# A change to a kernel

A Trainium2 kernel in raw Bass. Each change is traced through the code before it is run; then its result is given, and at the end why.

## The inputs

From the reference program:

~~~python
kernel_name = 'mk_gnn_preln_d1_gnn_r8_00ccca'
_drawn_inputs = setup_inputs
def setup_inputs(seed: int=0):
    np.random.seed(seed)
    _w = jnp.asarray
    def _rec_inputs():
        import jax
        import jax.numpy as jnp
        _gk = jax.random.key(seed)
        x = -0.0003713 + 1 * jax.random.normal(jax.random.fold_in(_gk, 1), (6250, 256), jnp.float32)
        _s = jax.random.randint(jax.random.fold_in(_gk, 2), (50000,), 0, 6250, jnp.int32)
        _d = jax.random.randint(jax.random.fold_in(_gk, 3), (50000,), 0, 6250, jnp.int32)
        _loop = jnp.arange(6250, dtype=jnp.int32)
        src = jnp.concatenate([_s, _d, _loop])
        dst = jnp.concatenate([_d, _s, _loop])
        _o = jnp.argsort(dst, stable=True)
        src = src[_o]
        dst = dst[_o]
        edge_attr_64 = -9.77346e-05 + 0.999888 * jax.random.normal(jax.random.fold_in(_gk, 12), (106250, 64), jnp.float32)
        return (x, src, dst, edge_attr_64)
    x, src, dst, edge_attr_64 = _rec_inputs()
    def _L0_gnn_setup():
        import jax, jax.numpy as jnp
        import numpy as np
        ALPHA = 0.2
        key = jax.random.key(seed)
        ks = jax.random.split(key, 6)
        N, E, F_IN, F_OUT, E_DIM = (6250, 100000, 256, 256, 64)
        h = jax.random.normal(ks[0], (N, F_IN), dtype=jnp.float32)
        e_feat = jax.random.normal(ks[1], (E, E_DIM), dtype=jnp.float32)
        W = jax.random.normal(ks[2], (F_OUT, F_IN), dtype=jnp.float32) * (1.0 / np.sqrt(F_IN))
        A = jax.random.normal(ks[3], (1, 2 * F_OUT + E_DIM), dtype=jnp.float32) * 0.05
        src = jax.random.randint(ks[4], (E,), 0, N, dtype=jnp.int32)
        dst = jax.random.randint(ks[5], (E,), 0, N, dtype=jnp.int32)
        return {'h': h, 'e_feat': e_feat, 'W': W, 'A': A, 'src': src, 'dst': dst}
    _L0_gnn_all = _L0_gnn_setup()
    _L0_gnn_in = {k: v for k, v in _L0_gnn_all.items() if k in ('W', 'A')}
    del _L0_gnn_all
    return {'x': x, 'src': src, 'dst': dst, 'edge_attr_64': edge_attr_64, 'L0_gnn_W': _L0_gnn_in['W'], 'L0_gnn_A': _L0_gnn_in['A']}
def setup_inputs(seed=0):
    import zlib
    import numpy as np
    out = dict(_drawn_inputs(seed))
    spreads = {}
    factors = {}
    for name, (base, spread) in spreads.items():
        noise = np.random.default_rng([zlib.crc32(name.encode()), seed]).standard_normal(out[name].shape)
        drawn = base * np.exp(spread * noise) if base else spread * noise
        out[name] = jnp.asarray(drawn.astype(out[name].dtype))
    for name, factor in factors.items():
        out[name] = (out[name] * factor).astype(out[name].dtype)
    return out
~~~

## The kernel

This version passes the check below. Parts that the changes do not touch are left out, as marked.

~~~python
from contextlib import ExitStack
import concourse.bass as bass
from concourse import mybir
from concourse.alu_op_type import AluOpType as ALU
ACT = mybir.ActivationFunctionType
F32 = mybir.dt.float32
BF16 = mybir.dt.bfloat16
I32 = mybir.dt.int32
I16 = mybir.dt.int16
AX = mybir.AxisListType
SLOPE = 0.2
EPS = 1e-5
BIG = 2.0 ** 100
TINY = 1e-30
UNROLL = 4
HALO = 64
SHARED = 6
PAD_NODE = 10 ** 6
def on_row(table, index_column):
    return dict(in_=table, in_offset=bass.IndirectOffsetOnAxis(ap=index_column, axis=0), out_offset=None)
class Step:
    def __init__(self, c, i=None):
        self.c, self.i = c, i
    def times(self, m, add=0):
        rest = m * self.c + add
        if self.i is None:
            return rest
        assert rest >= 0, "a wait's value stays above zero"
        return UNROLL * m * self.i + rest
    def turns(self, n, d=0):
        rest = (self.c + d) // n
        return rest if self.i is None else UNROLL // n * self.i + rest
    def plus(self, d):
        return Step(self.c + d, self.i)
def wait(engine, semaphore, value):
    if not isinstance(value, int) or value > 0:
        engine.wait_ge(semaphore, value)
def gnn_kernel(nc, x, src, dst, edge_attr, W, A, out):
    N, F = x.shape
    E, FE = edge_attr.shape
    WN = CH = 125
    NW, NC = N // WN, E // CH
    assert N == NW * WN and E == NC * CH and F == 256
    KF = F // 128
    ONE, S, ROW = F, F + 1, F + 2
# ... lines 46 to 53 left out
    G = NC // NW
    NB = NW + 1
    FRONT = 192
    PADDED = FRONT + CH * (NB * G - 2) + CH + HALO
# ... lines 58 to 66 left out
    dst16_pad = nc.dram_tensor("dst16_pad", (NB * G * CH,), I16).ap()
    table = nc.dram_tensor("node_table", (N, ROW), F32).ap()
    state = nc.dram_tensor("node_state", (N, ST), F32).ap()
    with ExitStack() as top:
        def sb(name, shape, dt, where=top):
            return where.enter_context(nc.sbuf_tensor(name, shape, dt))
        def ps(name, shape, where=top):
            return where.enter_context(nc.psum_tensor(name, shape, F32))
        def sem(name, where=top):
            return where.enter_context(nc.semaphore(name))
        x_all = sb("x_all", [WN, NW, F], F32)
        d_all = sb("d_all", [WN, NW], F32)
        d3 = sb("d3", [WN, NW + 3, 3], BF16)
        node_id = sb("node_id", [WN, NW + 3], F32)
        iota = sb("iota", [CH, 3 * WN], F32)
        src_all = sb("src_all", [CH, NC], I32)
        rel_all = sb("rel_all", [CH, NB * G], F32)
        flag = sb("flag", [1, 1], I32)
        ae_bc = sb("ae_bc", [WN, FE], F32)
        WT = sb("WT", [128, KF, F], F32)
        ident = sb("ident", [128, 128], F32)
        with ExitStack() as ctx:
# ... lines 89 to 106 left out
            first_node = sb("first_node", [CH, NB, G], I32, ctx)
# ... lines 108 to 172 left out
            def steps(engine, one):
                for k in range(NS):
                    one(Step(k))
            with nc.Block() as block:
                @block.sync
                def _(sp):
# ... lines 179 to 188 left out
                    for p, n in ((0, FRONT_P), (FRONT_P, CH - 1 - FRONT_P)):
                        sp.dma_start(line[p:p + n, :], bass.AP(tensor=dst.tensor, offset=dst.offset + EP * p,
# ... lines 191 to 215 left out
                def _(pool):
# ... lines 217 to 224 left out
                    nc.gpsimd.iota(first_node[:], pattern=[[WN, NB], [0, G]], base=0,
# ... lines 226 to 229 left out
                    nc.gpsimd.tensor_copy(node_id[:], node_i[:]).then_inc(iotas, 1)
# ... lines 231 to 234 left out
                    def one(k):
                        h = k.c % NH
                        for j, (t0, t1, ready, value) in enumerate((
# ... lines 238 to 242 left out
                            pool.dma_start(table_tiles[:, bass.ds(k.times(NT, t0), t1 - t0), :],
                                           hs[:, h, t0:t1, :]).then_inc(table_out[h][j], 16)
                    one(Step(0))
# ... lines 246 to 252 left out
                    for k in range(1, NS):
                        one(Step(k))
# ... lines 255 to 259 left out
                def _(pe):
# ... lines 261 to 314 left out
                    for k in range(NS):
                        if k == 2:
                            turn_rows()
                        one(Step(k))
# ... lines 319 to 321 left out
                def _(act):
# ... lines 323 to 331 left out
                    def relu(k, j):
# ... lines 333 to 337 left out
                        nc.scalar.activation(hs[:, k.c % NH, j, 0:F], x_all[:, bass.ds(k.times(NT, j), 1), :]
                                             .rearrange("p a f -> p (a f)"), ACT.Relu,
                                             bias=shift[:, h, j:j + 1], scale=rstd[:, h, j:j + 1]).then_inc(h_made, 1)
# ... lines 341 to 344 left out
                    def one(k):
                        for j in range(2, 8):
# ... lines 347 to 349 left out
                            if j == 7 and k.c + 1 < NS:
                                root(k.plus(1))
# ... lines 352 to 354 left out
                        if k.c + 1 < NS:
                            relu(k.plus(1), 0)
                            relu(k.plus(1), 1)
                        wait(act, dots_done, k.times(1, 1))
                        nc.scalar.copy(hs[:, k.c % NH, 0:ON_PE, S], dots_ps[:, :, 0]).then_inc(s_kept, 1)
                        nc.scalar.copy(d_all[:, bass.ds(k.times(NT), ON_PE)], dots_ps[:, :, 1]).then_inc(dots_free, 1)
# ... lines 361 to 364 left out
                    root(Step(0))
                    act.wait_ge(hs_set, 1)
                    relu(Step(0), 0)
                    relu(Step(0), 1)
# ... lines 369 to 377 left out
                def _(dve):
# ... lines 379 to 387 left out
                    def edges():
# ... lines 389 to 391 left out
                        for q in range(2):
                            dve.wait_ge(rows_turned, 3 + q)
                            cols = slice(1 + 5 * RB * q, 1 + 5 * RB * (q + 1))
# ... lines 395 to 399 left out
                        for n, (what, op) in enumerate((
                                (rel[:, 1:NB, 0], ALU.min), (rel[:, 0:NW, SHARED + 1], ALU.min),
# ... lines 402 to 410 left out
                    def normal(k, dots_of=None):
# ... lines 412 to 415 left out
                        for j in range(NT):
                            if j % GRP == 0:
                                wait(dve, x_in[h][j // GRP], 32 * k.turns(2, 2))
                            nc.vector.bn_stats(stats[:, j, :], x_all[:, bass.ds(k.times(NT, j), 1), :]
# ... lines 420 to 453 left out
                        scale = link(lambda: nc.vector.scalar_tensor_tensor(
                            out=rstd[:, h], in0=nt["step"][:], scalar=1.5, in1=nt["inv"][:], op0=ALU.add, op1=ALU.mult))
                        between(5)
                        reads(scale)
# ... lines 458 to 460 left out
                        assert n[0] == links
                    nc.vector.memset(line[96:CH, EP:EP + HALO], PAD_NODE).then_inc(line_set, 1)
                    nc.vector.memset(hs[:, :, :, ONE], 1.0).then_inc(hs_set, 1)
                    nc.vector.memset(ones[:], 1.0).then_inc(ones_made, 1)
                    nc.vector.memset(d3[:], 0.0).then_inc(split, 1)
                    nc.vector.memset(rel_all[:], -float(PAD_NODE)).then_inc(rows_kept, 1)
                    normal(Step(0))
                    dve.wait_ge(uv_summed, 1)
                    nc.vector.tensor_copy(uv_col[:].rearrange("p f s -> p (f s)"), uv_ps).then_inc(uv_kept, 1)
                    dve.wait_ge(uv_bc_summed, 1)
                    nc.vector.tensor_copy(uv_bc[:], uv_bc_ps[:]).then_inc(uv_bc_kept, 1)
                    dve.wait_ge(uv_bc_kept, 1)
                    def one(k):
                        wait(dve, dots_moved, k.times(1, 1))
                        if k.c + 1 < NS:
                            normal(k.plus(1), k)
                        for n in range(6 if k.c + 1 < NS else 0, 2 * ON_DVE):
                            dot(k, n // 2, n % 2)
                        wait(dve, dots_made, k.times(2 * ON_DVE, 2 * ON_DVE))
                        nc.vector.tensor_copy(d_all[:, bass.ds(k.times(NT, ON_PE), ON_DVE)],
                                              dots[:]).then_inc(dots_moved, 1)
                    dve.sem_inc(dots_moved, 1)
                    for k in range(NS):
                        if k == NS - 1:
                            edges()
                        one(Step(k))
                    dve.wait_ge(dots_free, NS + 1)
                    dve.wait_ge(dots_moved, NS + 1)
                    dve.wait_ge(bad_turned, 1)
                    nc.vector.tensor_reduce(bad_row[:, 0:1], bad_ps, AX.X, ALU.max).then_inc(bads, 1)
                    dve.wait_ge(bads, 4)
                    nc.vector.tensor_scalar(flag[:], bad_row[:, 0:1], 0.0, None, ALU.is_gt).then_inc(bads, 1)
                    high, mid, low_part = (d3[:, 1:NW + 1, k] for k in range(3))
                    for n, ins in enumerate((
                            lambda: nc.vector.tensor_copy(high, d_all[:]),
                            lambda: nc.vector.tensor_tensor(rest[:, 0], d_all[:], high, ALU.subtract),
                            lambda: nc.vector.tensor_copy(mid, rest[:, 0]),
                            lambda: nc.vector.tensor_tensor(rest[:, 1], rest[:, 0], mid, ALU.subtract),
                            lambda: nc.vector.tensor_copy(low_part, rest[:, 1]))):
                        dve.wait_ge(split, n + 1)
                        ins().then_inc(split, 1)
        shared = dict(locals())
        sorted_path(nc, shared)
        general_path(nc, shared)
def sorted_path(nc, g):
    x_all, d3, node_id, iota, ae_bc, WT, ident = (g[k] for k in (
        "x_all", "d3", "node_id", "iota", "ae_bc", "WT", "ident"))
    src_all, rel_all, flag = (g[k] for k in ("src_all", "rel_all", "flag"))
    table, dst_pad, dst16_pad = (g[k] for k in ("table", "dst_pad", "dst16_pad"))
    FRONT_P = g["FRONT_P"]
    edge_attr, out = (g[k] for k in ("edge_attr", "out"))
    WN, CH, NW, NC, NB, G, F, FE, KF, ROW, S, FRONT = (g[k] for k in (
        "WN", "CH", "NW", "NC", "NB", "G", "F", "FE", "KF", "ROW", "S", "FRONT"))
    GE = G * CH
    WIDE = CH + 2 * HALO
    LEFT, RIGHT = SHARED + 1, SHARED - 1
    chunk_list = ([(-1, G - RIGHT + b) for b in range(RIGHT)] + [(0, b) for b in range(G)]
                  + [(1, b) for b in range(LEFT)])
    PER_WINDOW = len(chunk_list)
    parts = [range(0, 6), range(6, 12), range(12, 17), range(17, 22), range(22, PER_WINDOW)]
    EARLY = 4
    assert RIGHT + G == 22
    def in_window(w, n):
        kb, b = chunk_list[n]
        if w.i is not None:
            return True
        return 0 <= G * (w.c + kb) - 1 + b < NC
    with ExitStack() as ctx:
        def sb(name, shape, dt):
            return ctx.enter_context(nc.sbuf_tensor(name, shape, dt))
        def ps(name, shape):
            return ctx.enter_context(nc.psum_tensor(name, shape, F32))
        def sem(name):
            return ctx.enter_context(nc.semaphore(name))
        FULL = 128
        rows = sb("gathered_rows", [FULL, UNROLL, G, ROW], F32)
        index = sb("index", [FULL, UNROLL, G], I32)
        ef = sb("ef", [CH, 2, G, FE], F32)
        ef_a = sb("ef_a", [CH, G, FE], F32)
        ee = sb("ee", [CH, 2, G], F32)
# ... lines 541 to 547 stand in the diff
        cut = sb("cut", [G, 2, WIDE - 1], F32)
        fwd = sb("fwd", [G, WIDE], F32)
        bwd = sb("bwd", [G, WIDE], F32)
        top = sb("top", [G, CH], F32)
        both = sb("both", [CH, 2, G], F32)
        leaky = sb("leaky", [CH, 2, G], F32)
        below = sb("below", [CH, G], F32)
        ex = sb("ex", [CH, 2, G], F32)
        rel = sb("rel", [CH, 2, G], F32)
        wts = sb("wts", [CH, PER_WINDOW, WN], F32)
        den = sb("den", [WN, 2], F32)
        agg = sb("agg", [WN, F], F32)
        aggT = sb("aggT", [128, KF, WN], F32)
        o = sb("o", [WN, 2, F], F32)
        acc = ps("acc", [WN, 2, 512])
        z_ps = ps("z_ps", [WN, F])
        aggT_ps = ps("aggT_ps", [128, KF, WN])
        d_ps = ps("d_ps", [CH, 2, 512])
        turn_bank = ps("turn_bank", [CH, 512])
        three_ps = turn_bank[0:G, 0:3 * CH]
        wide_ps = three_ps[:, CH - HALO:2 * CH + HALO]
        top_ps = turn_bank[:, 3 * CH:3 * CH + G]
        ae_ps = ps("ae_ps", [CH, FE])
        loaded = [sem(f"loaded{h}") for h in range(2)]
        prepared = sem("prepared")
        index_made = sem("index_made")
        index_cleared = sem("index_cleared")
        gathered = [sem(f"gathered{s}") for s in range(UNROLL)]
        slot_free = sem("slot_free")
        ef_a_made = sem("ef_a_made")
        ee_made = sem("ee_made")
        ae_kept = sem("ae_kept")
        r_cleared = sem("r_cleared")
# ... lines 581 to 586 stand in the diff
        fall_made = sem("fall_made")
        scanned = sem("scanned")
        top_made = sem("top_made")
        top_turned = sem("top_turned")
        near_made = sem("near_made")
        both_made = sem("both_made")
        leaky_made = sem("leaky_made")
        below_made = sem("below_made")
        ex_made = sem("ex_made")
        rel_kept = sem("rel_kept")
        wts_made = sem("wts_made")
        wts_used = sem("wts_used")
        den_made = sem("den_made")
        agg_made = sem("agg_made")
        agg_turned = sem("agg_turned")
        aggT_kept = sem("aggT_kept")
        z_made = sem("z_made")
        o_made = sem("o_made")
        stored = [sem(f"stored{h}") for h in range(2)]
        pool_at = sem("pool_at")
        pe_at = sem("pe_at")
        def steps(engine, one):
            turns = (NW - 2) // UNROLL - 1
            for c in range(UNROLL):
                one(Step(c))
            with engine.Fori(0, turns) as i:
                for c in range(UNROLL):
                    one(Step(UNROLL + c, i))
            for c in range(UNROLL + UNROLL * turns, NW + 2):
                one(Step(c))
        def has(k, d, n):
            return k.i is not None or 0 <= k.c + d < n
        def if_sorted(engine, body):
            bad = engine.value_load(flag[0:1, 0:1], min_val=0, max_val=1)
            with engine.If(bad == 0):
                body()
            with engine.Else():
                engine.nop()
        with nc.Block() as block:
            @block.sync
            def _(sp):
                def load(k):
                    h = k.c % 2
                    edges = k.times(GE)
                    wait(sp, prepared, k.times(1, -1))
                    if has(k, 0, NW):
                        for p, n in ((0, FRONT_P), (FRONT_P, CH - FRONT_P)):
                            sp.dma_start(ef[p:p + n, h], edge_attr[bass.ds(edges, GE), :].rearrange(
                                "(g p) c -> p g c", p=CH)[p:p + n]).then_inc(loaded[h], 16)
                    sp.dma_start(dst_bc[:, h], dst16_pad[bass.ds(edges, GE)].partition_broadcast(128)
                                 ).then_inc(loaded[h], 16)
                    sp.dma_start(dst_wide[:, h], wide_rows(dst_pad, k)).then_inc(loaded[h], 16)
                def wide_rows(padded, k):
                    at = padded[bass.ds(k.times(GE, FRONT - CH - HALO), (G - 1) * CH + WIDE)]
                    return bass.AP(tensor=at.tensor, offset=at.offset, ap=[[CH, G], [1, WIDE]])
                def one(k):
                    h = k.c % 2
                    if has(k, 2, NB):
                        load(k.plus(2))
                    if has(k, -2, NW):
                        w = k.plus(-2)
                        wait(sp, o_made, k.times(1, -1))
                        for p, n in ((0, FRONT_P), (FRONT_P, WN - FRONT_P)):
                            sp.dma_start(out[bass.ds(w.times(WN, p), n), :], o[p:p + n, h]).then_inc(stored[h], 16)
                def body():
                    load(Step(0))
                    load(Step(1))
                    steps(sp, one)
                    sp.wait_ge(stored[0], 32 * ((NW + 1) // 2))
                    sp.wait_ge(stored[1], 32 * (NW // 2))
                if_sorted(sp, body)
            @block.gpsimd
            def _(pool):
                def one(k):
                    s = k.c % UNROLL
                    if not has(k, 0, NW):
                        return
                    wait(pool, slot_free, k.times(1, 1))
                    wait(pool, index_made, k.times(1, 1))
                    pool.sem_inc(pool_at, 1)
                    for j in range(G):
                        pool.indirect_dma_start(out=rows[:, s, j, :],
                                                **on_row(table, index[:, s, j:j + 1])).then_inc(gathered[s], 16)
                def body():
                    nc.gpsimd.memset(index[:], 0).then_inc(index_cleared, 1)
                    pool.sem_inc(slot_free, UNROLL)
                    steps(pool, one)
                if_sorted(pool, body)
            @block.tensor
# ... lines 676 to 682 stand in the diff
                        hot = [(is_dst[:, CH * b:CH * b + CH], 1)]
                        if b < LEFT:
                            hot.append((is_dst[:, GE + CH * b:GE + CH * b + CH], 0))
                        if b >= G - RIGHT:
                            at = GE + CH * (LEFT + b - (G - RIGHT))
                            hot.append((is_dst[:, at:at + CH], 2))
                        for n, (one_hot, w) in enumerate(hot):
                            mm = nc.tensor.matmul(d_ps[:, h, 3 * b:3 * b + 3], one_hot, d3_now[:, h, w, :],
                                                  start=(n == 0), stop=(n == len(hot) - 1))
                    mm.then_inc(d_summed, 1)
                def sums(w, part):
                    mine = [n for n in parts[part] if in_window(w, n)]
                    if mine:
                        wait(pe, wts_made, w.times(5, part))
                    first = next(n for n in range(PER_WINDOW) if in_window(w, n))
                    last = max(n for n in range(PER_WINDOW) if in_window(w, n))
                    for n in mine:
                        kb, b = chunk_list[n]
                        chunk = G * (w.c + kb) - 1 + b
                        mm = nc.tensor.matmul(acc[:, w.c % 2, 0:F + 1], wts[:, n, :],
                                              rows[0:CH, chunk // G % UNROLL, chunk % G, 0:F + 1],
                                              start=(n == first), stop=(n == last))
                    if mine:
                        mm.then_inc(wts_used, 1)
                    if part == 0 and mine:
                        pe.wait_ge(wts_used, w.times(5, 0))
                        pe.sem_inc(slot_free, 1)
                def wide(k):
                    h = k.c % 2
                    if has(k, 0, NW):
                        wait(pe, r_made, k.times(1, 1))
                    wait(pe, r_passed, k.times(1))
                    wait(pe, both_made, k.times(1))
                    for n in range(3):
                        mm = nc.tensor.transpose(three_ps[:, CH * n:CH * n + CH], r[:, h, n:n + G], ident[0:CH, 0:CH])
                    mm.then_inc(wide_turned, 1)
                def turn_agg(k):
                    wait(pe, agg_made, k.times(1, 1))
                    wait(pe, aggT_kept, k.times(1))
                    for c in range(KF):
                        mm = nc.tensor.transpose(aggT_ps[:, c, :], agg[:, 128 * c:128 * c + 128], ident[0:WN, 0:WN])
                    mm.then_inc(agg_turned, 1)
                def outer(k):
                    wait(pe, aggT_kept, k.times(1, 1))
                    wait(pe, o_made, k.times(1))
                    for c in range(KF):
                        mm = nc.tensor.matmul(z_ps[:], aggT[:, c, :], WT[:, c, :], start=(c == 0), stop=(c == KF - 1))
                    mm.then_inc(z_made, 1)
                def one(k):
                    w = k.plus(-1)
                    last = k.i is None and k.c == NB - 1
                    if last:
                        wide(k)
                    if has(k, -1, NW):
                        wait(pe, agg_made, k.times(1, -2))
                        sums(w, 0)
                        sums(w, 1)
                    if has(k, -2, NW):
                        turn_agg(k.plus(-2))
                    if has(k, -1, NW):
                        sums(w, 2)
                    if has(k, -2, NW):
                        outer(k.plus(-2))
                    if has(k, 0, NB) and not last:
                        wide(k)
                    if has(k, -1, NW):
                        sums(w, 3)
                    if has(k, 0, NB):
                        wait(pe, top_made, k.times(1, 1))
                        pe.sem_inc(pe_at, 1)
                        nc.tensor.transpose(top_ps, top[:], ident[0:G, 0:G]).then_inc(top_turned, 1)
                    if has(k, 1, NB):
                        targets(k.plus(1))
                    if has(k, -1, NW):
                        sums(w, 4)
                def body():
                    targets(Step(0))
                    steps(pe, one)
                if_sorted(pe, body)
            @block.scalar
# ... lines 763 to 768 stand in the diff
                        indices(k.plus(2))
                    if has(k, -2, NW):
                        wait(act, den_made, k.times(2, -2))
                        wait(act, agg_turned, k.times(1, -2))
                        nc.scalar.mul(agg[:], acc[:, h, 0:F], den[:, 1:2]).then_inc(agg_made, 1)
                        wait(act, agg_turned, k.times(1, -1))
                        wait(act, z_made, k.times(1, -2))
                        nc.scalar.copy(aggT[:].rearrange("p k n -> p (k n)"),
                                       aggT_ps[:].rearrange("p k n -> p (k n)")).then_inc(aggT_kept, 1)
# ... lines 778 to 807 stand in the diff
                    if has(k, 0, NW):
                        nc.vector.tensor_tensor(ef_a[:], ef[:, h], ae_ps[:].unsqueeze(1).broadcast_to([CH, G, FE]),
                                                ALU.mult).then_inc(ef_a_made, 1)
                    dve.wait_ge(fall_made, k.times(2, 1))
                    nc.vector.tensor_scalar(cut[:, h, :], fall[:], BIG, None, ALU.mult).then_inc(fall_made, 1)
                    if has(k, 0, NW):
                        dve.wait_ge(ef_a_made, k.times(1, 1))
                        nc.vector.tensor_reduce(ee[:, h, :], ef_a[:], AX.X, ALU.add).then_inc(ee_made, 1)
                    dve.wait_ge(fall_made, k.times(2, 2))
                    dve.sem_inc(prepared, 1)
                def weights(w, part):
                    mine = [n for n in parts[part] if in_window(w, n)]
                    if not mine:
                        return
                    wait(dve, wts_used, w.times(5, part - 5) if w.i is not None or w.c else 0)
                    for n in mine:
                        kb, b = chunk_list[n]
                        h = (w.c + kb) % 2
                        at = WN * (1 - kb)
                        ins = nc.vector.tensor_scalar(wts[:, n, :], iota[:, at:at + WN], rel[:, h, b:b + 1],
                                                      ex[:, h, b:b + 1], ALU.is_equal, ALU.mult)
                    ins.then_inc(wts_made, 1)
                def one(k):
                    h = k.c % 2
                    if has(k, -2, NW):
                        dve.wait_ge(wts_used, k.times(5, -6))
                        nc.vector.tensor_scalar(den[:, 0:1], acc[:, h, F:F + 1], TINY, None, ALU.max).then_inc(den_made, 1)
                        dve.wait_ge(den_made, k.times(2, -3))
                        nc.vector.reciprocal(den[:, 1:2], den[:, 0:1]).then_inc(den_made, 1)
                    if has(k, 0, NB):
                        dve.wait_ge(d_summed, k.times(1, 1))
# ... lines 839 to 846 stand in the diff
                        dve.wait_ge(ee_made, k.times(1, 1))
                        nc.vector.tensor_tensor(r[:, h, 2:G + 2], rows[0:CH, s, :, S], ee[:, h, :],
                                                ALU.add).then_inc(r_made, 1)
                        dve.wait_ge(r_made, k.times(1, 1))
                        nc.vector.tensor_copy(r[:, 1 - h, 0:2], r[:, h, G:G + 2]).then_inc(r_passed, 1)
                    if has(k, 0, NB):
                        wait(dve, r_passed, k.times(1))
                        dve.wait_ge(d_kept, k.times(1, 1))
                        nc.vector.tensor_tensor(both[:, 0, :], r[:, h, 1:G + 1], d_dst[:], ALU.add).then_inc(near_made, 1)
                        dve.wait_ge(wide_turned, k.times(1, 1))
                        nc.vector.tensor_tensor_scan(fwd[:, 1:HALO + CH], cut[:, h, 0:HALO + CH - 1],
                                                     wide_ps[:, 1:HALO + CH], -BIG, ALU.add, ALU.max)
                        nc.vector.tensor_tensor_scan(bwd[:, WIDE - 2:HALO - 1:-1], cut[:, h, WIDE - 2:HALO - 1:-1],
                                                     wide_ps[:, WIDE - 2:HALO - 1:-1], -BIG, ALU.add,
                                                     ALU.max).then_inc(scanned, 1)
                        dve.wait_ge(scanned, k.times(1, 1))
                        nc.vector.tensor_tensor(top[:], fwd[:, HALO:HALO + CH], bwd[:, HALO:HALO + CH],
                                                ALU.max).then_inc(top_made, 1)
                        dve.wait_ge(top_turned, k.times(1, 1))
                        nc.vector.tensor_tensor(both[:, 1, :], top_ps, d_dst[:], ALU.add).then_inc(both_made, 1)
                        dve.wait_ge(near_made, k.times(1, 1))
                        dve.wait_ge(both_made, k.times(1, 1))
                        nc.vector.scalar_tensor_tensor(out=leaky[:], in0=both[:], scalar=SLOPE, in1=both[:],
                                                       op0=ALU.mult, op1=ALU.max).then_inc(leaky_made, 1)
                        dve.wait_ge(leaky_made, k.times(1, 1))
                        nc.vector.tensor_tensor(below[:], leaky[:, 0], leaky[:, 1], ALU.subtract).then_inc(below_made, 1)
                        dve.wait_ge(ex_made, k.times(1, 1))
                        dve.wait_ge(rel_kept, k.times(1, 1))
                    if has(k, -1, NW):
                        weights(k.plus(-1), EARLY)
                    if has(k, 0, NW):
                        for part in range(EARLY):
                            weights(k, part)
                    if has(k, -2, NW):
                        dve.wait_ge(z_made, k.times(1, -1))
                        wait(dve, stored[h], 32 * k.turns(2, -2))
                        nc.vector.tensor_tensor(o[:, h, :], z_ps[:], x_all[:, bass.ds(k.times(1, -2), 1), :]
                                                .rearrange("p a f -> p (a f)"), ALU.add).then_inc(o_made, 1)
# ... lines 885 to 895 stand in the diff
def general_path(nc, g):
    x_all, d_all, ae_bc, WT, ident, flag = (g[k] for k in ("x_all", "d_all", "ae_bc", "WT", "ident", "flag"))
    table, state, src, dst, edge_attr, out = (g[k] for k in ("table", "state", "src", "dst", "edge_attr", "out"))
    S, WN, CH, NW, NC, F, FE, KF, ROW, ST, N = (g[k] for k in ("S", "WN", "CH", "NW", "NC", "F", "FE", "KF", "ROW", "ST", "N"))
    DEN, MAX, DCOL = F, F + 1, F + 2
    with ExitStack() as ctx:
        def sb(name, shape, dt):
            return ctx.enter_context(nc.sbuf_tensor(name, shape, dt))
        def ps(name, shape):
            return ctx.enter_context(nc.psum_tensor(name, shape, F32))
        def sem(name):
            return ctx.enter_context(nc.semaphore(name))
        first = sb("first", [WN, 10, ST], F32)
        later = sb("later", [CH, CH], F32)
        ones = sb("g_ones", [CH, CH], F32)
        si = sb("si", [CH, 1], I32)
        di = sb("di", [CH, 1], I32)
        ef = sb("g_ef", [CH, FE], F32)
        efj = sb("g_efj", [CH, FE], F32)
        hg = sb("hg", [CH, ROW], F32)
        sg = sb("sg", [CH, ST], F32)
        sn = sb("sn", [CH, ST], F32)
        col = sb("col", [CH, 8], F32)
        arg = sb("arg", [CH, 2], F32)
        ex = sb("g_ex", [CH, 2], F32)
        rep = sb("rep", [CH, 2, CH], F32)
        row = sb("row", [CH, 2, CH], F32)
        eq = sb("eq", [CH, CH], F32)
        m1 = sb("m1", [CH, CH], F32)
        m2 = sb("m2", [CH, CH], F32)
        wt = sb("g_wt", [CH, CH], F32)
        dup = sb("dup", [CH, CH], F32)
        so = sb("so", [CH, 1], I32)
        row_ps = ps("row_ps", [CH, 2, CH])
        sum_ps = ps("sum_ps", [CH, F + 1])
        st = sb("st", [WN, ST], F32)
        rden = sb("g_rden", [WN, 2], F32)
        agg = sb("g_agg", [WN, F], F32)
        aggT = sb("g_aggT", [128, KF, WN], F32)
        ob = sb("g_ob", [WN, F], F32)
        aggT_ps = ps("g_aggT_ps", [128, KF, WN])
        z_ps = ps("g_z_ps", [WN, F])
        made = sem("g_made")
        first_out = sem("g_first_out")
        loaded = sem("g_loaded")
        gathered = sem("g_gathered")
        rows_turned = sem("g_rows_turned")
        rep_made = sem("g_rep_made")
        first_ready = sem("g_first_ready")
        arg_made = sem("g_arg_made")
        ex_made = sem("g_ex_made")
        wt_made = sem("g_wt_made")
        summed = sem("g_summed")
        v = sem("g_v")
        new_state = sem("g_new_state")
        scattered = sem("g_scattered")
        state_in = sem("g_state_in")
        agg_made = sem("g_agg_made")
        agg_turned = sem("g_agg_turned")
        aggT_kept = sem("g_aggT_kept")
        z_made = sem("g_z_made")
        den_made = sem("g_den_made")
        ob_made = sem("g_ob_made")
        pool_at = sem("g_pool_at")
        stored = sem("g_stored")
        chunk_ops = 14
        def if_unsorted(engine, body):
            bad = engine.value_load(flag[0:1, 0:1], min_val=0, max_val=1)
            with engine.If(bad == 1):
                body()
            with engine.Else():
                engine.nop()
        with nc.Block() as block:
            @block.sync
            def _(sp):
                def body():
                    sp.sem_inc(first_out, 16)
                    with sp.Fori(0, 5) as b:
                        sp.wait_ge(first_ready, b + 1)
                        sp.dma_start(state.rearrange("(t p) f -> p t f", p=WN)[:, bass.ds(10 * b, 10), :],
                                     first[:]).then_inc(first_out, 16)
                    sp.wait_ge(first_out, 16 * 6)
                    def load(c):
                        sp.dma_start(si[:], src[bass.ds(CH * c, CH)].rearrange("(p a) -> p a", a=1)).then_inc(loaded, 16)
                        sp.dma_start(di[:], dst[bass.ds(CH * c, CH)].rearrange("(p a) -> p a", a=1)).then_inc(loaded, 16)
                        sp.dma_start(ef[:], edge_attr[bass.ds(CH * c, CH), :]).then_inc(loaded, 16)
# ... lines 982 to 988 left out
                    with sp.Fori(0, NW) as w:
                        sp.wait_ge(ob_made, w + 1)
                        sp.dma_start(st[:], state[bass.ds(WN * w, WN), :]).then_inc(state_in, 16)
                        sp.wait_ge(ob_made, w + 2)
                        sp.dma_start(out[bass.ds(WN * w, WN), :], ob[:]).then_inc(stored, 16)
# ... lines 994 to 996 left out
            def _(pool):
                def body():
# ... lines 999 to 1003 left out
                    with pool.Fori(0, NC) as c:
                        pool.wait_ge(loaded, 48 * c + 48)
# ... lines 1006 to 1010 left out
                        pool.indirect_dma_start(out=state, out_offset=bass.IndirectOffsetOnAxis(ap=so[:], axis=0),
# ... lines 1012 to 1046 left out
            def _(dve):
                def body():
# ... lines 1049 to 1054 left out
                    with dve.Fori(0, 5) as b:
                        dve.wait_ge(first_out, 16 * b + 16)
                        nc.vector.tensor_copy(first[:, :, DCOL], d_all[:, bass.ds(10 * b, 10)]).then_inc(first_ready, 1)
                    with dve.Fori(0, NC) as c:
# ... lines 1059 to 1064 left out
                        dve.wait_ge(loaded, 48 * c + 48)
# ... lines 1066 to 1076 left out
                        then(nc.vector.tensor_scalar(eq[:], row[:, 0, :], dstf, None, ALU.is_equal))
# ... lines 1078 to 1096 left out
                    with dve.Fori(0, NW) as w:
# ... lines 1098 to 1106 left out
                        nc.vector.tensor_tensor(ob[:], z_ps[:], x_all[:, bass.ds(w, 1), :].rearrange("p a f -> p (a f)"),
# ... lines 1108 to 1123 left out
~~~

## The check

Each version is built for the chip and then run in the instruction-level simulator with its race detector on. The run must end, and the outputs must be finite and agree with the reference within bounds. A version can fail by a data race, a semaphore race, a deadlock, NaN or inf, wrong values, a read of memory that it has not written, or a refusal by the build. The simulator fills memory that was never written with NaN and refuses most reads of bytes that still belong to an earlier tile.

## Change 1, to the kernel above

~~~diff
--- before.py
+++ after.py
@@ -541,7 +541,10 @@
         r = sb("r", [CH, 2, G + 2], F32)
         dst_bc = sb("dst_bc", [128, 2, GE], I16)
         is_dst = sb("is_dst", [WN, GE + (LEFT + RIGHT) * CH], BF16)
+        apart = sb("apart", [WN, GE + (LEFT + RIGHT) * CH], BF16)
+        one_col = sb("one_col", [WN, 1], F32)
         d3_now = sb("d3_now", [WN, 2, 3, 3], BF16)
+        id_now = sb("id_now", [WN, 2, 3], F32)
         d_dst = sb("d_dst", [CH, G], F32)
         dst_wide = sb("dst_wide", [G, 2, WIDE], I32)
         fall = sb("fall", [G, WIDE - 1], F32)
@@ -581,6 +584,10 @@
         r_made = sem("r_made")
         r_passed = sem("r_passed")
         wide_turned = sem("wide_turned")
+        one_set = sem("one_set")
+        id_kept = sem("id_kept")
+        d3_kept = sem("d3_kept")
+        apart_made = sem("apart_made")
         is_dst_made = sem("is_dst_made")
         d_summed = sem("d_summed")
         d_kept = sem("d_kept")
@@ -676,7 +683,8 @@
             def _(pe):
                 def targets(k):
                     h = k.c % 2
-                    wait(pe, is_dst_made, k.times(1, 1))
+                    wait(pe, d3_kept, k.times(1, 1))
+                    wait(pe, is_dst_made, k.times(3, 3))
                     wait(pe, d_kept, k.times(1, -1))
                     here = [b for b in range(G) if k.i is not None or k.c < 2 or G * k.c - 1 + b < NC]
                     for b in here:
@@ -763,6 +771,26 @@
             def _(act):
                 def indices(k):
                     nc.scalar.copy(index[0:CH, k.c % UNROLL, :], src_all[:, bass.ds(k.times(G), G)]).then_inc(index_made, 1)
+                views = ((slice(0, GE), slice(0, GE), 1),
+                         (slice(GE, GE + LEFT * CH), slice(0, LEFT * CH), 0),
+                         (slice(GE + LEFT * CH, None), slice(GE - RIGHT * CH, GE), 2))
+                def one_hots(k):
+                    h = k.c % 2
+                    n_loads = 4
+                    if has(k, 0, NW):
+                        act.wait_ge(loaded[h], 16 * n_loads * k.turns(2, 2))
+                    else:
+                        act.wait_ge(loaded[h], 16 * (n_loads * k.turns(2) + 2))
+                    wait(act, is_dst_made, k.times(3))
+                    wait(act, id_kept, k.times(1, 1))
+                    for to, of, w in views:
+                        nc.scalar.activation(apart[:, to], dst_bc[0:WN, h, of], ACT.Abs, scale=-1.0,
+                                             bias=id_now[:, h, w:w + 1]).then_inc(apart_made, 1)
+                    wait(act, d_summed, k.times(1))
+                    act.wait_ge(apart_made, k.times(3, 3))
+                    for to, of, w in views:
+                        nc.scalar.activation(is_dst[:, to], apart[:, to], ACT.Relu, scale=-1.0,
+                                             bias=one_col[:]).then_inc(is_dst_made, 1)
                 def one(k):
                     h = k.c % 2
                     if has(k, 2, NW):
@@ -778,30 +806,32 @@
                     if has(k, 0, NB):
                         wait(act, below_made, k.times(1, 1))
                         nc.scalar.activation(ex[:, h, :], below[:], ACT.Exp).then_inc(ex_made, 1)
+                    if has(k, 2, NB):
+                        one_hots(k.plus(2))
                 def body():
                     act.wait_ge(index_cleared, 1)
                     indices(Step(0))
                     indices(Step(1))
+                    act.wait_ge(one_set, 1)
+                    one_hots(Step(0))
+                    one_hots(Step(1))
                     steps(act, one)
                 if_sorted(act, body)
             @block.vector
             def _(dve):
-                def hot(k):
+                def ids(k):
+                    h = k.c % 2
+                    wait(dve, d_summed, k.times(1, -1))
+                    wait(dve, apart_made, k.times(3, -3))
+                    nc.vector.tensor_copy(id_now[:, h], node_id[:, bass.ds(k.times(1), 3)]).then_inc(id_kept, 1)
+                    nc.vector.tensor_copy(d3_now[:, h], d3[:, bass.ds(k.times(1), 3), :]).then_inc(d3_kept, 1)
+                def edge_terms(k):
                     h = k.c % 2
                     n_loads = 4
                     if has(k, 0, NW):
                         dve.wait_ge(loaded[h], 16 * n_loads * k.turns(2, 2))
                     else:
                         dve.wait_ge(loaded[h], 16 * (n_loads * k.turns(2) + 2))
-                    wait(dve, d_summed, k.times(1))
-                    for to, of, w in ((slice(0, GE), slice(0, GE), 1),
-                                      (slice(GE, GE + LEFT * CH), slice(0, LEFT * CH), 0),
-                                      (slice(GE + LEFT * CH, None), slice(GE - RIGHT * CH, GE), 2)):
-                        nc.vector.tensor_scalar(is_dst[:, to], dst_bc[0:WN, h, of],
-                                                node_id[:, bass.ds(k.times(1, w), 1)], None, ALU.is_equal)
-                    nc.vector.tensor_copy(d3_now[:, h], d3[:, bass.ds(k.times(1), 3), :]).then_inc(is_dst_made, 1)
-                def edge_terms(k):
-                    h = k.c % 2
                     wait(dve, fall_made, k.times(2))
                     nc.vector.tensor_tensor(fall[:], dst_wide[:, h, 0:WIDE - 1], dst_wide[:, h, 1:WIDE],
                                             ALU.subtract).then_inc(fall_made, 1)
@@ -839,8 +869,8 @@
                         nc.vector.tensor_reduce(d_dst[:], d_ps[:, h, 0:3 * G].rearrange("p (g c) -> p g c", c=3), AX.X, ALU.add).then_inc(d_kept, 1)
                         wait(dve, wts_made, k.times(5, -2))
                         nc.vector.tensor_copy(rel[:, h, :], rel_all[:, bass.ds(k.times(G), G)]).then_inc(rel_kept, 1)
-                    if has(k, 1, NB):
-                        hot(k.plus(1))
+                    if has(k, 2, NB):
+                        ids(k.plus(2))
                     if has(k, 0, NW):
                         s = k.c % UNROLL
                         dve.wait_ge(gathered[s], 16 * G * k.turns(UNROLL, UNROLL))
@@ -885,11 +915,13 @@
                     if has(k, 1, NB):
                         edge_terms(k.plus(1))
                 def body():
+                    nc.vector.memset(one_col[:], 1.0).then_inc(one_set, 1)
                     nc.vector.tensor_copy(ae_ps[:], ae_bc[:]).then_inc(ae_kept, 1)
                     nc.vector.memset(r[:], 0.0).then_inc(r_cleared, 1)
                     dve.wait_ge(ae_kept, 1)
                     dve.wait_ge(r_cleared, 1)
-                    hot(Step(0))
+                    ids(Step(0))
+                    ids(Step(1))
                     edge_terms(Step(0))
                     steps(dve, one)
                 if_sorted(dve, body)
~~~

### Trace

1. Hunks in order.
 - Allocations: `apart` [125, 3625] BF16, `one_col`, and `id_now` [125, 2, 3]. `is_dst` and `d3_now` stay.
 - Semaphores: `one_set`, `id_kept`, `d3_kept`, `apart_made`.
 - PE `targets`: the wait becomes `d3_kept` k+1 and `is_dst_made` 3k+3.
 - Scalar: new `one_hots`, which reads `dst_bc`, `id_now` and `one_col` and writes `apart` and `is_dst`. It is called for k+2 at the end of `one`, and for 0 and 1 in `body`.
 - Vector: `hot` is removed. `ids` copies `node_id` and `d3` into halves, and `edge_terms` takes over the `loaded` wait.
 - Vector `one`: `hot(k+1)` becomes `ids(k+2)`.
 - Vector `body`: a memset of `one_col`, then `ids(Step(0))`, `ids(Step(1))`, `edge_terms(Step(0))`.

2. Constants: NW = 50, NC = 850, G = 17, NB = 51, GE = 2125, LEFT = 7, RIGHT = 5. `is_dst` is 2125 + 12·125 = 3625 wide. The views are 0..2125, 2125..3000 (source 0..875) and 3000..3625 (source 1500..2125), so widths match. The printed SBUF tensors come to about 197,000 bytes per partition, `apart`'s 7250 included, against roughly 208 KiB usable. That leaves over 15 KB, so space closes.

3. Values. Abs gives |id − dst| from int16 input and an F32 [125, 1] bias. Non-equal integers differ by at least 1, and BF16 rounding cannot take such a difference below 1. Relu(1 − apart) then gives 1 on equality and 0 otherwise. The Trainium skill (ScalarE page) gives func(scale·in + bias) with a per-partition bias operand and lists relu and abs among the functions that every set holds, so alternating with Exp raises no table question. The operands are SBUF and start at partition 0. This closes on arithmetic.

4. `one_col` is written before `one_set` 1, and ACT runs `act.wait_ge(one_set, 1)` before `one_hots(Step(0))`. `id_now` is written with `id_kept`, and `one_hots(K)` waits `id_kept` K+1. Both first reads are ordered.

5. Could `ids(K)` overwrite `id_now[K%2]` while `one_hots(K-2)` reads it? It waits `apart_made` 3K−3, which counts one_hots 0..K−2. For K = 2 that is 3, the last Abs of one_hots(0). The same call waits `d_summed` K−1, so targets(K−2) has finished with that half of `d3_now`. For K = 0 and 1 the values are at most zero and the halves are fresh. Closed by those two waits.

6. `apart` is reused across steps: `wait(act, is_dst_made, k.times(3))` makes the previous Relus complete first. `is_dst` is single-buffered: Relu waits `d_summed` K, so targets(K−1) has read it. PE waits `is_dst_made` 3K+3, meaning all three of this step. Each counter is raised by one engine only.

7. Is there a cycle? At the start, ACT runs one_hots(0) and then one_hots(1), whose Relu waits `d_summed` 1. PE targets(0) needs `d3_kept` 1 and `is_dst_made` 3, both supplied.
 In a middle trip k = 20, ACT ends with one_hots(22), whose Relu needs `d_summed` 22, from targets(21) in PE one(20). That needs one_hots(21), done in ACT one(19), and `top_made` 21, from DVE one(20). DVE gets there after ids(22), which needs `apart_made` 63: one_hots(20), run in ACT one(18). Load(22) needs `prepared` 21, from edge_terms(20) in DVE one(19).
 In the tail, one(48) calls one_hots(50): has(50, 0, 50) is false, so the else branch waits 16·(4·25+2), which matches 25 full loads and two DMAs. No cycle is found.

8. `dst_bc` has lost its reader on the vector queue, so its overwriter needs checking. SP has `wait(sp, prepared, k.times(1, -1))` and then `sp.dma_start(dst_bc[:, h], ...)`. Load(K) rewrites the half that step K−2 reads, after `prepared` K−1, which is raised at the end of edge_terms(K−2). Formerly `hot(K-2)` came before that on the same vector queue. Now the reads are ACT's Abs instructions in one_hots(K−2). Does `prepared` K−1 imply they are done?

9. Middle trip, K = 22: `prepared` 21 comes from edge_terms(20), in DVE one(19). Earlier in one(19) DVE runs `dve.wait_ge(ex_made, k.times(1, 1))` = 20, ACT's Exp of one(19). ACT issues that Exp after one_hots(20), which closed one(18), and one_hots(20) itself waited `apart_made` 63 before its Relus. The Abs reads are therefore complete. Ordered, by `ex_made`.

10. First trips. K = 3: `prepared` 2 comes from edge_terms(1) at the end of DVE one(0), after `ex_made` 1. ACT's first Exp follows one_hots(1) of `body`, so it is ordered.
 K = 2: `prepared` 1 comes from edge_terms(0) in DVE `body`, before any `ex_made` wait. What precedes it on DVE: `ae_kept`, `r_cleared`, ids(0) and ids(1) with waits at most zero, `loaded[0]` 64, `fall_made` 1 and 2, and `ef_a_made` 1. All are raised by DVE itself or by SP's DMAs; none is raised by ACT.

11. So SP one(0) runs load(2): has(0, 2, 51) holds, `prepared` ≥ 1 is met, and the DMA writes `dst_bc[:, 0]`. Meanwhile ACT's one_hots(0) waits only on `loaded[0]` 64 and `id_kept` 1, the same events that let edge_terms(0) begin, and then reads `dst_bc[0:WN, 0, ...]` in three Abs instructions totalling 3625 elements. The Trainium skill's overview says engines run in parallel and synchronise only through semaphores. No chain leads from `apart_made` 3 to load(2)'s issue: SP's other wait, `o_made`, applies only from k = 2 on. The read and the overwrite are unordered.

12. Would timing hide it? ACT at about 0.83 ns per element needs over 3 µs, while DVE's two passes of 1088 elements plus small ones take a similar span, and the DMA adds about 2 µs of its own. The stale data would probably survive, so values may well be right, but a detector that looks for ordering does not depend on that margin.

13. Does load(2) also spoil the `loaded[0]` wait? It issues only after DVE saw 64, so load(0) alone has already met the value. No semaphore race arises there. `dst_wide` and `ef` halves are still read by DVE before `prepared`, so they remain covered.

14. Weighing: arithmetic, space, operand legality, counts and progress all close. One fault remains, at the first reuse of `dst_bc` half 0: SP's load(2) write against ACT's one_hots(0) reads. It lacks an ordering edge on every schedule, while later trips get one from `ex_made`. The forecast is a data race reported on `dst_bc`; the doubt is only whether the detector needs real overlap in time.

Verdict before the run: it fails with a data race (chance of passing: 10 in 100).

### Result

The version failed with a data race.

~~~text
RaceCondition: Single-core race (core 0)
WRITE(dst_bc) without proper synchronization with prior op READ(dst_bc) which is Activation instruction #97, but this WRITE is only synchronized with Activation instructions through #94. The current op is SDMA packets on HWDGE queue of SP (qSPDynamicHW) engines 0,1,2,3,4,5,6,7,8,9,10,11,12,13,14,15 (#41 on engine 0).
Prior Instruction I-2592 : ACT Activation wait:S[id_kept]>=1 out=[dt.bfloat16@apart_set:[[3625, 125], [1, 2125]]] in=[dt.int16@dst_bc_set:[[4250, 125], [1, 2125]], dt.float32@id_now_set+1:[[6, 125], [1, 1]], -1, 0] func=ActivationFunctionType.Abs  update:S[apart_made]++1
Current Instruction I-843 :  SP DMACopy out=[dt.int16@dst_bc_set:[[4250, 128], [1, 2125]]] in=[dt.int16@dst16_pad_set+4250:[[0, 128], [1, 2125]]] queue=qSPDynamicHW mode=Copy oob_is_err=True cce_op=AluOpType.bypass single_packet=False ant_dge_precooked=True  update:S[loaded0]+=16
~~~

## Trying a fix

Step 11 found it. Activation #97, I-2592, is the first Abs of one_hots(0) (id_now offset 1); I-843, sourced at 4250 = 2·2125, is load(2)'s write to dst_bc half 0. Its issue is synchronized only through #94, so SP needs apart_made 3K−3.

~~~diff
--- before.py
+++ after.py
@@ -637,4 +637,5 @@
                     edges = k.times(GE)
                     wait(sp, prepared, k.times(1, -1))
+                    wait(sp, apart_made, k.times(3, -3))
                     if has(k, 0, NW):
                         for p, n in ((0, FRONT_P), (FRONT_P, CH - FRONT_P)):
~~~

For load(2) the new wait is 3, all three Abs reads of one_hots(0); loads 0 and 1 get -3 and 0 and skip it. Load(K) needs one_hots(K-2), which needs only earlier loads, so no cycle appears: load(22) waits for 63, raised in ACT one(18). No space is added. The remaining risk is a second race hidden by the early stop, though the other new buffers have counted waits. Chance of passing: 88 in 100.

The patched version passed the check.

The pass confirms that the SP wait supplies the missing order; the patched version was not run on a chip. The patch cures the fault. From load(3) on, `ex_made` already gives that order, so the wait adds none there. At load(2) it also holds back the `ef` and `dst_wide` DMAs, which do not touch `dst_bc`, and so gives up their possible overlap with the Abs reads. Placed directly before the `dst_bc` DMA, it would leave the `ef` DMAs free and, besides the `dst_bc` DMA, hold back only the `dst_wide` DMA behind it.

## Why change 1 failed

Engines are ordered only by semaphores: the Trainium skill's overview says so and calls unsynchronised access a real hazard. In the passing kernel `hot(Step(0))` stood ahead of `edge_terms(Step(0))` on DVE's strictly FIFO queue, and `prepared` was raised only after the wait for `fall_made` 2, so it covered the reads. In change 1 the reads are ACT's, and nothing that load(2) waits for follows them, so a chip may overwrite targets still being read; how often it would was not measured.

The trace in hindsight. The forecast before the first run was right. Steps 10 and 11 decided it, and step 9 correctly cleared the later trips through `ex_made`. On the doubt left in steps 12 and 14, the message words its report as missing synchronisation and says nothing of timing. Whether the accesses overlapped in time, and whether values would have stayed right, it does not show. The pass of the patched version, with one added wait, agrees with the steps that closed space, counts and progress. Step 12's durations are estimates that carry no weight in the verdict.

To carry over. When a buffer's reads move to another engine, check that the semaphore guarding its refill still implies those reads are complete, and do so separately for the first reuse, where the waits that order later trips may not have run yet.
